# A change to a kernel

A Trainium2 kernel in raw Bass. Each change is traced through the code before it is run; then its result is given, and at the end why.

## The inputs

From the reference program:

~~~python
kernel_name = 'mk_prb_d1_jaxref_r8_83dc16'
~~~

The reference program's inputs, by name, type and shape:

~~~text
L0_attn_hidden_states: float32 [4, 1024, 256]
L0_attn_w_q: float32 [256, 256]
L0_attn_w_k: float32 [256, 256]
L0_attn_w_v: float32 [256, 256]
L0_attn_w_o: float32 [256, 256]
L0_attn_eg_w1: float32 [64, 256]
L0_attn_eg_b1: float32 [64]
L0_attn_eg_w2: float32 [1, 64]
L0_attn_eg_b2: float32 [1]
L0_attn_memory_gate: float32 [16]
L0_attn_fine_memories: float32 [4, 16, 16, 16]
L0_attn_fine_memory_norms: float32 [4, 16, 16]
L0_ffn_gate_weight: float32 [8, 256]
L0_ffn_w_gate: float32 [8, 176, 256]
L0_ffn_w_up: float32 [8, 176, 256]
L0_ffn_w_down: float32 [8, 256, 176]
L0_ffn_sw_gate: float32 [352, 256]
L0_ffn_sw_up: float32 [352, 256]
L0_ffn_sw_down: float32 [256, 352]
~~~

## The kernel

This version passes the check below. Parts that the changes do not touch are left out, as marked.

~~~python
import numpy as np
import concourse.bass as bass
from concourse import mybir
from contextlib import ExitStack
F32 = mybir.dt.float32
F32R = mybir.dt.float32r
BF16 = mybir.dt.bfloat16
I32 = mybir.dt.int32
ALU = mybir.AluOpType
ACT = mybir.ActivationFunctionType
AX = mybir.AxisListType
P = 128
B, SEQ, H = 4, 1024, 256
T = B * SEQ
NTA = T // P
NT = SEQ // P
NS = 2
ST = SEQ // NS
TS = ST // P
KC = H // P
NH, HD, NM = 16, 16, 4
HH = NH // KC
HE = HD + 1
E, F, FS = 8, 176, 352
TOP = 2
FC = F // 2
G1 = H // 4
EPS = 1e-6
LN_EPS = 1e-5
NP = NH // 2
PP = NP // KC
MV = NM * (HD + 1) + HE
WN = 2 * HD + 2 * (NM + 1)
SF = (P, P, FS - 2 * P)
SF_ORDER = (2, 0, 1)
NBLK = TOP * T // P + E - 1
UNROLL = 4
SLOTS = -(-(NBLK + 1) // UNROLL) * UNROLL
NI = SLOTS + 8
WUP = KC * E * 2 * F
WQKV = KC * 3 * H
W_PIECE, Q_PIECE = WUP // B, WQKV // B
D_PIECE = E * 2 * H // B
def places(nc, scope):
    def sb(name, shape, dt=F32):
        return scope.enter_context(nc.sbuf_tensor(name, shape, dt))
    def bank(name):
        return scope.enter_context(nc.psum_tensor(name, [P, 512], F32))
    def sem(name):
        return scope.enter_context(nc.semaphore(name))
    return sb, bank, sem
def three(pe, out, a, b, start, stop):
    pe.matmul(out, a[0], b[0], start=start, stop=False)
    pe.matmul(out, a[0], b[1], start=False, stop=False)
    return pe.matmul(out, a[1], b[0], start=False, stop=stop)
def chain(eng, done, before=0):
    links = [0]
    def link(ins):
        links[0] += 1
        ins.then_inc(done, 1)
        eng.wait_ge(done, before + links[0])
    return link, links
TOKEN_LINKS = 15
def tokens_phase(nc, d, c, w):
    with ExitStack() as scope:
        sb, bank, sem = places(nc, scope)
# ... lines 67 to 98 left out
        def carve(buffer, n, m=None):
            size = n * (m or 1)
            part = old[buffer][:, taken[buffer]:taken[buffer] + size]
            taken[buffer] += size
            return part if m is None else part.rearrange("p (n m) -> p n m", m=m)
# ... lines 104 to 133 left out
        POOL_LINKS = 3
        NB = NS * len(SF)
# ... lines 136 to 158 left out
            def tokens(u, index):
                sp.dma_start(x_in[u][:, :, :], x_tok[bass.ds(index, 1), :, :, :]
                             .rearrange("b p t c -> p (b t) c")).then_inc(s_x[u], 16)
# ... lines 162 to 197 left out
        def _(pe):
# ... lines 199 to 202 left out
            with pe.Fori(0, B // 2) as it:
                for u in range(2):
                    b = it * 2 + (2 + u)
                    for s in range(NS):
                        pe.wait_ge(s_xn, b * NT + (s + 1) * TS)
                        for kc in range(KC):
# ... lines 209 to 216 left out
                            mm.then_inc(s_xT, 1)
                    def hidden(k):
                        s, f = k // len(SF), SF_ORDER[k % len(SF)]
                        sup = slice(s * ST, (s + 1) * ST)
# ... lines 221 to 238 left out
                    def logits(s):
                        pe.wait_ge(s_silu, b * NB + s * len(SF) + 1)
                        pe.wait_ge(s_xl, b * NS * KC + KC + s + 1)
                        if s:
                            pe.wait_ge(s_lg, b * NS + s)
                        for j in range(TS):
                            mm = pe.matmul(ps_a[s][:, j * E:(j + 1) * E],
                                           logitT[SF[2]:SF[2] + E, j * P:(j + 1) * P],
                                           c["ident"][SF[2]:SF[2] + E, SF[2]:SF[2] + E],
                                           start=True, stop=True)
                        mm.then_inc(s_lgT, 1)
                    def down(s):
                        pe.wait_ge(s_hl, b * NB + (s + 1) * len(SF))
                        for j in range(TS):
                            if j % 2 == 0:
                                pe.wait_ge(s_base, b * 2 * NS + 2 * s + j // 2 - 1)
                            for f in range(len(SF)):
                                mm = three(pe, ps_y[j // 2][:, (j % 2) * H:(j % 2 + 1) * H],
                                           [hT[i][0:SF[f], f, j * P:(j + 1) * P] for i in range(2)],
                                           [sd[i][0:SF[f], f, :] for i in range(2)],
                                           f == 0, f == len(SF) - 1)
                            if j % 2:
                                mm.then_inc(s_y, 1)
# ... lines 262 to 289 left out
            def normed(b, u, stored):
                act.wait_ge(s_rstd, b + 1)
                act.wait_ge(s_xst[u], stored)
                for t in range(NT):
                    act.activation(xn[u][:, t, :], x_in[u][:, t, :], ACT.Identity,
                                   bias=shift[:, t:t + 1], scale=rstd[:, t:t + 1]).then_inc(s_xn, 1)
# ... lines 296 to 305 left out
                    def silu_of(k):
                        s, f = k // len(SF), SF_ORDER[k % len(SF)]
                        act.wait_ge(s_g, b * NB + k + 1)
                        act.wait_ge(s_gu, b * NB + k - 1)
                        ins = act.activation(silu[0:SF[f], k % 2, :], ps_g[k % 2][0:SF[f], :], ACT.Silu)
                        if f == 2:
                            act.wait_ge(s_lgT, b * NS + s)
                            ins = act.activation(logitT[SF[2]:SF[2] + E, :],
                                                 ps_g[k % 2][SF[2]:SF[2] + E, :], ACT.Copy)
                        ins.then_inc(s_silu, 1)
                    def high(k):
                        s, f = k // len(SF), SF_ORDER[k % len(SF)]
                        act.wait_ge(s_gu, b * NB + k + 1)
                        act.wait_ge(s_y, b * 2 * NS + 2 * s)
                        act.activation(hT[0][0:SF[f], f, :], hf[0:SF[f], k % 2, :], ACT.Copy).then_inc(s_hh, 1)
                    def logits_out(s):
                        act.wait_ge(s_lgT, b * NS + s + 1)
                        act.wait_ge(s_slot, b)
                        act.activation(logit[:, s * TS:(s + 1) * TS, :],
                                       ps_a[s][:, 0:TS * E].rearrange("p (t e) -> p t e", e=E),
                                       ACT.Copy).then_inc(s_lg, 1)
# ... lines 327 to 356 left out
            def norm_stats(b, u, loaded):
                dve.wait_ge(s_x[u], loaded)
                dve.wait_ge(s_xn, b * NT)
                for t in range(NT):
                    ins = dve.bn_stats(stats[:, t, :], x_in[u][:, t, :])
                ins.then_inc(s_st, 1)
                dve.wait_ge(s_st, b + 1)
                dve.memset(tick[:, :], 0.0)
                for t in range(NT):
                    ins = dve.bn_aggr(meanvar[:, t, :], stats[:, t, :])
                ins.then_inc(s_mv, 1)
            norm_stats(2, 0, 32)
            dve.wait_ge(c["s_load"], c["n_load"] * 16)
            dve.tensor_copy(before_bf[:, :], c["before"][:, :]).then_inc(s_pro, 1)
# ... lines 371 to 383 left out
                    def rows_of(k):
                        f = SF_ORDER[k % len(SF)]
                        dve.wait_ge(s_silu, b * NB + k + 1)
                        dve.wait_ge(s_u, b * NB + k + 1)
                        dve.wait_ge(s_hl, b * NB + k - 1)
                        dve.tensor_tensor(hf[0:SF[f], k % 2, :], ps_u[k % 2][0:SF[f], :],
                                          silu[0:SF[f], k % 2, :], ALU.mult).then_inc(s_gu, 1)
                    def low(k):
                        f = SF_ORDER[k % len(SF)]
                        dve.wait_ge(s_hh, b * NB + k + 1)
                        dve.tensor_tensor(hT[1][0:SF[f], f, :], hf[0:SF[f], k % 2, :],
                                          hT[0][0:SF[f], f, :].bitcast(F32), ALU.subtract).then_inc(s_hl, 1)
                    def residual(s):
                        for j in range(2):
                            dve.wait_ge(s_y, b * 2 * NS + 2 * s + j + 1)
                            dve.wait_ge(s_bst[s], b * 16)
                            t = s * TS + 2 * j
                            dve.tensor_tensor(base_sb[:, s, 2 * j:2 * j + 2, :],
                                              ps_y[j][:, :].rearrange("p (t n) -> p t n", n=H),
                                              x_in[u][:, t:t + 2, :], ALU.add).then_inc(s_base, 1)
# ... lines 404 to 419 left out
                    def over_experts(x):
                        return x.unsqueeze(2).broadcast_to([P, NT, E])
# ... lines 422 to 468 left out
            def per_block(x):
                return x.unsqueeze(1).broadcast_to([P, NI, E])
# ... lines 471 to 525 left out
            def scale_and_shift(b):
                link, links = chain(pool, s_pool, b * POOL_LINKS)
                pool.wait_ge(s_mv, b + 1)
                link(pool.tensor_tensor(varp[:, :], meanvar[:, :, 1], ln_eps[:, :], ALU.add))
                link(pool.tensor_tensor(rstd[:, :], varp[:, :], half_neg[:, :], ALU.pow))
                link(pool.tensor_tensor(shift[:, :], meanvar[:, :, 0], neg[:, :], ALU.mult))
                pool.tensor_tensor(shift[:, :], shift[:, :], rstd[:, :], ALU.mult).then_inc(s_rstd, 1)
# ... lines 533 to 548 left out
TABLE_LINKS = 0
def experts_phase(nc, d, c, w):
    with ExitStack() as scope:
        sb, bank, sem = places(nc, scope)
# ... lines 553 to 578 left out
        def _(sp):
            def numbers(j, buf):
                at = sp.value_load(c["start"][0:1, j], min_val=0, max_val=E * T - P)
                sp.dma_start(g_i[buf][:, :], d["lists"][bass.ds(at, P), :]).then_inc(s_gi[buf], 16)
# ... lines 583 to 587 left out
            with sp.Fori(0, SLOTS // UNROLL) as it:
                for u in range(UNROLL):
                    n = it * UNROLL + (u + 4)
                    q = u % 2
                    sp.wait_ge(s_ga[(u + 2) % UNROLL], it * 16 + (16 if u < 2 else 32))
                    numbers(bass.ds(n + 2, 1), (u + 2) % UNROLL)
                    sp.wait_ge(s_y, n - 1)
# ... lines 595 to 599 left out
            for q in range(2):
                sp.wait_ge(s_yst[q], 16 + 8 * SLOTS + (16 if q == 0 else 0))
            for i in range(UNROLL):
                sp.wait_ge(s_gi[i], 16 * (SLOTS // UNROLL + 1 + (i < 2)))
        @block.tensor
        def _(pe):
            def transposed(j_buf, q):
                for kc in range(KC):
                    mm = pe.transpose(ps_x[q][:, kc * P:(kc + 1) * P], xg[j_buf][:, kc * P:(kc + 1) * P],
                                      c["ident"][:, :])
                mm.then_inc(s_xT, 1)
# ... lines 611 to 614 left out
            def down(at_dn, n, q):
                pe.wait_ge(s_hl, n - 1)
                pe.wait_ge(s_y, n - 3)
                for f in range(2):
                    cols = bass.ds(at_dn + f * H, H)
                    mm = three(pe, ps_y[q][:, 0:H], [hb[q][i][:, f, :] for i in range(2)],
                               [w["wd"][i][:, cols] for i in range(2)], f == 0, f == 1)
                mm.then_inc(s_dn, 1)
            with pe.Fori(0, SLOTS // UNROLL) as it:
                word = pe.value_load(c["pack"][0:1, bass.ds(it, 1)], min_val=0, max_val=E ** (UNROLL + 2) - 1)
                def columns(j):
                    expert = word // E ** (j + 2) % E
                    return expert * (2 * F), expert * (2 * H)
                at = [columns(-2), columns(-1), columns(0)]
                for u in range(UNROLL):
# ... lines 630 to 639 left out
                    if u < UNROLL - 1:
                        at.append(columns(u + 1))
                    pe.wait_ge(s_ga[(u + 2) % UNROLL], it * 16 + (16 if u < 2 else 32))
                    transposed((u + 2) % UNROLL, q)
                    down(at_dn, n, q)
# ... lines 645 to 654 left out
            def high_tokens(q):
                act.activation(xb[q][0][:, :, :], ps_x[q][:, 0:H].rearrange("p (k n) -> p k n", k=KC),
                               ACT.Copy).then_inc(s_xh, 1)
# ... lines 658 to 686 left out
            def result(n, q, stored):
                dve.wait_ge(s_dn, n - 1)
                dve.wait_ge(s_yst[q], stored)
                dve.tensor_copy(y_sb[q][:, :], ps_y[q][:, 0:H]).then_inc(s_y, 1)
# ... lines 691 to 707 left out
        def _(pool):
# ... lines 709 to 712 left out
            def fetch(buf, seen, loaded):
                pool.wait_ge(s_gi[buf], loaded)
                pool.wait_ge(s_tick, seen - 1)
                pool.tensor_tensor(tick_e[:, :], c["lane"][:, :], c["lane"][:, :],
                                   ALU.add).then_inc(s_tick, 1)
                pool.indirect_dma_start(xg[buf][:, :], None, d["xn"],
                                        bass.IndirectOffsetOnAxis(ap=g_i[buf][:, :], axis=0)
                                        ).then_inc(s_ga[buf], 16)
# ... lines 721 to 724 left out
            with pool.Fori(0, SLOTS // UNROLL) as it:
                for u in range(UNROLL):
                    n = it * UNROLL + (u + 4)
                    pool.wait_ge(s_xT, n + 2)
                    fetch((u + 1) % UNROLL, n + 6, it * 16 + (32 if u < UNROLL - 1 else 48))
            for i in range(UNROLL):
                pool.wait_ge(s_ga[i], 16 * (SLOTS // UNROLL + 1 + (i < 1)))
def attention_order():
    fill = {t: [] for t in range(NT)}
    fill[0] = [("k", 0, 1, 0), ("split", 0, 1, 0), ("v", 0, 4, 0)]
    fill[1] = [("k", 0, 1, 1), None, ("v", 0, 5, 0)]
    fill[2] = [("split", 0, 1, 1), None, ("v", 0, 6, 0)]
    fill[3] = [None, None, ("v", 0, 7, 0)]
    fill[4] = [("xT", 1, 0, 0), ("xT", 1, 0, 1), ("q", 1, 0, 0), ("q", 1, 0, 1)]
    fill[5] = [("k", 1, 0, 0), ("split", 1, 0, 0), ("k", 1, 0, 1)]
    fill[6] = [("split", 1, 0, 1), ("v", 1, 0, 0), ("v", 1, 1, 0)]
    fill[7] = [("v", 1, 2, 0), ("v", 1, 3, 0)]
    order = [("norms", 0, 0, 0)]
    for t in range(NT):
        more = fill[t] + [None] * 4
        order += [("scores", 0, t, 0), ("scores", 0, t, 1)]
        if t:
            order.append(("fine", 0, t - 1, 0))
        else:
            order.append(("mean", 0, 0, 0))
        order += [("coarseT", 0, t, 0), ("scores", 0, t, 2), ("scores", 0, t, 3)]
        if t:
            order.append(("fine", 0, t - 1, 1))
        order += [("hidden", 0, t, 0), more[0], ("keys", 0, t, 0)]
        if t > 1:
            order.append(("oproj", 0, t - 2, 0))
        if t < NT - 1:
            order.append(("norms", 0, t + 1, 0))
        if t == 0:
            order.append(("weights", 0, 0, 0))
        order += [more[1], ("local", 0, t, 0), more[2], ("gate", 0, t, 0)]
        if t < NT - 1:
            order.append(("state", 0, t, 0))
        order.append(more[3])
        if t:
            order.append(("outT", 0, t - 1, 0))
    last = NT - 1
    order += [("xT", 1, 1, 0), ("fine", 0, last, 0), ("xT", 1, 1, 1), ("fine", 0, last, 1),
              ("oproj", 0, last - 1, 0), ("q", 1, 1, 0), ("q", 1, 1, 1), ("outT", 0, last, 0),
              ("oproj", 0, last, 0)]
    return [x for x in order if x]
ATT_ORDER = attention_order()
NR = 8
RING = [x for x in ATT_ORDER if x[0] not in ("weights", "split")]
TURN = {use: n for n, use in enumerate(RING)}
def attention_phase(nc, d, c, w):
    with ExitStack() as scope:
        sb, bank_, sem = places(nc, scope)
        x_in = sb("xn_in", [P, NT, H])
        xT = [sb(f"a_xT{i}", [P, KC, ST], F32R) for i in range(2)]
        sqT, skT = sb("sqT", [P, KC, SEQ]), sb("skT", [P, KC, SEQ])
        v1 = sb("v1", [P, NT, NH, HE])
        keep, gate = sb("keep", [P, NH]), sb("gate_s", [P, NH])
        half_b2 = sb("half_b2", [P, 1])
        ones = sb("ones", [P, P])
        q_st = sb("q_st", [P, NP, SEQ], F32R)
        k_st = sb("k_st", [P, NP, SEQ], F32R)
        parts = {what: [sb(f"{what}_part{i}", [P, KC, ST], F32R) for i in range(2)] for what in ("q", "k")}
        mem = sb("mem_all", [P, NP, MV])
        mem_part = [sb(f"mem_part{i}", [P, NP, MV], F32R) for i in range(2)]
        fine_st = sb("fine_st", [P, NP, NM, 2, HD], F32R)
        coarse_st = sb("coarse_st", [P, NP, WN], F32R)
        norm_bd = sb("norm_bd", [P, KC, PP, NM, 2])
        alive = sb("alive", [P, NM + 1])
        nsum = sb("nsum", [P, NM + 1])
        elu_e, elu_r = sb("elu_e", [P, 2, ST]), sb("elu_r", [P, 2, ST])
        qsum, qtot, qmean = sb("qsum", [P, KC, NS]), sb("qtot", [P, KC]), sb("qmean", [P, KC, P])
        mw, mw_m = sb("mw", [P, NP, NM, 2]), sb("mw_m", [P, 2, NP, 2])
        probs = sb("probs", [P, 4, 4, P])
        k_tok = sb("k_tok", [P, H])
        state, kvm = sb("state", [P, KC, HH * HE]), sb("kvm", [P, KC, HH * HE])
        den = sb("den", [P, NH])
        rn_of = [sb(f"rn{q}", [P, NP, NM + 1, 2]) for q in range(2)]
        local, coarseT = sb("local", [P, H]), sb("coarseT", [P, KC, P])
        coarse_of = [sb(f"coarse{q}", [P, H]) for q in range(2)]
        hid, e_t = sb("hid", [G1, P]), sb("e_t", [P, 3])
        coef, coef_c = sb("coef", [P, NP, NM, 2]), sb("coef_c", [P, NH])
        rest = sb("rest", [P, H])
        prod, part = sb("prod", [P, NP, NM, 2 * HD]), sb("part", [P, NP, 2, 2 * HD])
        att = sb("att", [P, H])
        attT = [sb(f"attT{q}", [P, KC, P]) for q in range(2)]
        from_b, cw_b = sb("from_b", [P, TOP, NT], I32), sb("cw_b", [P, TOP, NT])
        yg = [sb(f"yg{i}", [P, TOP, H]) for i in range(4)]
        tick_a = sb("tick_a", [P, 1])
        total = sb("total", [P, NT, H])
        low_rows = probs[:, :, :, :].rearrange("p a b c -> p (a b c)")[:, 0:NP * MV]
        ring = [bank_(f"a_ring{i}") for i in range(NR)]
        s_gexp, s_nsum, s_pro, s_ones, s_pdve = (
            sem("a_gexp"), sem("a_nsum"), sem("a_pro"), sem("a_ones"), sem("a_pdve"))
        s_dve, s_pool = sem("a_dve"), sem("a_pool")
        s_tick, s_qtot = sem("a_tick"), sem("a_qtot")
        s_ga = [sem(f"a_ga{i}") for i in range(4)]
        s_x, s_bx, s_out, s_fb, s_yc, s_ysum, s_sum = (
            sem("a_x"), sem("a_bx"), sem("a_out"), sem("a_fb"), sem("a_yc"), sem("a_ysum"),
            sem("a_sum"))
        ready = {name: sem(f"a_ps_{name}") for name in
                 ("xT", "q", "v", "mean", "k", "norms", "keys", "scores", "outT", "coarseT",
                  "hidden", "local", "gate", "state", "fine", "oproj")}
        s_xh, s_xl, s_v = sem("a_xh"), sem("a_xl"), sem("a_v")
        s_elu, s_elu_used, s_sq, s_sk = sem("a_elu"), sem("a_elu_used"), sem("a_sq"), sem("a_sk")
        s_ph, s_pl, s_st = ({what: sem(f"a_{n}_{what}") for what in ("q", "k")} for n in ("ph", "pl", "st"))
        s_mem, s_mh, s_zero = sem("a_mem"), sem("a_mh"), sem("a_zero")
        s_qmean, s_mean, s_mx, s_mexp = sem("a_qmean"), sem("a_mean"), sem("a_mx"), sem("a_mexp")
        s_ktok, s_probs, s_kvm, s_state, s_local = (
            sem("a_ktok"), sem("a_probs"), sem("a_kvm"), sem("a_state"), sem("a_local"))
        s_coarse, s_coarseT, s_hid, s_e, s_prod = (
            sem("a_coarse"), sem("a_coarseT"), sem("a_hid"), sem("a_e"), sem("a_prod"))
        s_rest, s_att, s_attT = sem("a_rest"), sem("a_att"), sem("a_attT")
        DVE_LINKS, POOL_LINKS = 78, 25
# ... lines 839 to 845 left out
        STACKED = 16 * 3 * NP
        per_batch += [(s_ph[what], NS) for what in "qk"] + [(s_pl[what], NS) for what in "qk"]
        per_batch += [(s_st[what], NS * STACKED) for what in "qk"]
        stage_times = {
            "xT": NS * KC, "q": NS * KC, "v": NT, "mean": 1, "k": NS * KC, "norms": NT, "keys": NT,
            "scores": 4 * NT, "outT": NT, "coarseT": NT, "hidden": NT, "local": NT, "gate": NT,
            "state": NT - 1, "fine": KC * NT, "oproj": NT}
        per_batch += [(ready[name], n) for name, n in stage_times.items()]
        elus = [(x[0], x[2], x[3]) for x in ATT_ORDER if x[0] in ("q", "k") and x[1] == 1]
        elus += [(x[0], x[2], x[3]) for x in ATT_ORDER if x[0] in ("q", "k") and x[1] == 0]
        elu_turn = {x: i for i, x in enumerate(elus)}
        last_reader = {
            "xT": s_xl, "q": s_elu, "k": s_elu, "v": s_v, "mean": s_mean, "norms": s_coarse,
            "keys": s_ktok, "scores": s_probs, "outT": s_attT, "coarseT": s_coarseT, "hidden": s_hid,
            "local": s_local, "gate": s_e, "state": s_kvm, "fine": s_prod, "oproj": s_sum}
        def nth(name, n, j):
            return {"xT": n * KC + j, "q": n * KC + j, "k": n * KC + j, "scores": 4 * n + j,
                    "fine": KC * n + j}.get(name, n) + 1
        def read_count(b, name, n, j):
            if name in ("q", "k"):
                return b * len(elus) + elu_turn[(name, n, j)] + 1
            return b * stage_times[name] + nth(name, n, j)
        def bank(name, n, j):
            return ring[[TURN[x] for x in RING if x[0] == name and x[2:] == (n, j)][0] % NR]
        def use_bank(pe, b, item, items):
            n = TURN[item]
            before = [(k, b) for k in range(n - NR, -1, -NR)]
            k = n + NR * ((len(RING) - 1 - n) // NR)
            before += [(k, b - 1)]
            while k - NR > n:
                k -= NR
                before += [(k, b - 1)]
            for k, bb in before:
                name, off, m, j = RING[k]
                if bb is b and RING[k] not in items:
                    continue
                at = read_count(bb + off, name, m, j)
                if not isinstance(at, int) or at > 0:
                    pe.wait_ge(last_reader[name], at)
                break
            return ring[n % NR]
        x_src = d["xn"].rearrange("(b t p) c -> b p t c", t=NT, p=P)
        base_src = d["base"].rearrange("(b t p) c -> b p t c", t=NT, p=P)
        out_v = d["out"].rearrange("(b s t p) c -> b s p t c", s=NS, t=TS, p=P)
        first = [x for x in ATT_ORDER if x[1] == 1]
        final = [x for x in ATT_ORDER if x[1] == 0]
        def over_batches(eng, walk):
            walk(0, first)
            with eng.Fori(1, B) as b:
                walk(b, ATT_ORDER)
            walk(B, final)
        block = scope.enter_context(nc.Block())
        @block.sync
        def _(sp):
            def fetch(b):
                sp.dma_start(x_in[:, :, :], x_src[bass.ds(b - 1, 1), :, :, :].rearrange("b p t c -> p (b t) c")
                             ).then_inc(s_x, 16)
            def stack(what, b, s):
                to = {"q": q_st, "k": k_st}[what]
                sp.wait_ge(s_pl[what], b * NS + s + 1)
                sp.wait_ge(ready["fine"], (b - 1) * KC * NT + (s + 1) * KC * TS)
                for g in range(PP):
                    for r in range(2):
                        for slot, i in enumerate((0, 1, 0) if what == "q" else (0, 0, 1)):
                            sp.dma_start(to[64 * r + HD * slot:64 * r + HD * (slot + 1), g:NP:PP,
                                            s * ST:(s + 1) * ST].bitcast(F32),
                                         parts[what][i][(2 * g + r) * HD:(2 * g + r + 1) * HD, :, :].bitcast(F32)
                                         ).then_inc(s_st[what], 16)
            def rest_of(b, more):
                sp.wait_ge(s_out, b * 16 * NS)
                sp.dma_start(total[:, :, :], base_src[bass.ds(b - 1, 1), :, :, :]
# ... lines 917 to 934 left out
            sp.wait_ge(s_zero, 2)
            for what in "qk":
                stack(what, 1, 0)
            with sp.Fori(1, B) as b:
                rest_of(b, True)
            rest_of(B, False)
            sp.wait_ge(s_out, (B + 1) * NS * 16)
        @block.tensor
        def _(pe):
            pe.wait_ge(s_ones, 1)
            for m in range(KC):
                mm = pe.matmul(ring[NR - 1][:, 0:NM], ones[:, :], c["norms"][:, m, :],
                               start=(m == 0), stop=(m == KC - 1))
            mm.then_inc(s_nsum, 1)
            pe.wait_ge(s_pro, 1)
            def walk(b, items):
                for item in items:
                    what, off, n, j = item
                    if what in ("weights", "split"):
                        continue
                    bb, t = b + off, n
                    tok = slice(t * P, (t + 1) * P)
                    ps = use_bank(pe, b, item, items)
                    if what == "xT":
                        pe.wait_ge(s_x, bb * 16 + 16)
                        for i in range(TS):
                            mm = pe.transpose(ps[:, i * P:(i + 1) * P],
                                              x_in[:, n * TS + i, j * P:(j + 1) * P], c["ident"][:, :])
                    elif what in ("q", "k"):
                        pe.wait_ge(s_xl, bb * NS * KC + (n + 1) * KC)
                        for kc in range(KC):
                            at = kc * 3 * H + (what == "k") * H + j * P
                            mm = three(pe, ps[:, :], [w["wqkv"][i][:, at:at + P] for i in range(2)],
                                       [xT[i][:, kc, :] for i in range(2)],
                                       kc == 0, kc == KC - 1)
                    elif what == "v":
                        pe.wait_ge(s_xl, bb * NS * KC + (t // TS + 1) * KC)
                        for kc in range(KC):
# ... lines 973 to 989 left out
                    elif what == "scores":
                        pe.wait_ge(s_st["k"], b * NS * STACKED + (t // TS + 1) * STACKED)
                        rows = slice(64 * (j % 2), 64 * (j % 2) + 3 * HD)
                        for i in range(PP):
                            g = (j // 2) * PP + i
                            mm = pe.matmul(ps[:, i * P:(i + 1) * P], k_st[rows, g, tok], q_st[rows, g, tok],
                                           start=True, stop=True)
                    elif what == "outT":
                        pe.wait_ge(s_att, b * NT + t + 1)
                        for m in range(KC):
                            mm = pe.transpose(ps[:, m * P:(m + 1) * P], att[:, m * P:(m + 1) * P], c["ident"][:, :])
                    elif what == "oproj":
                        pe.wait_ge(s_attT, b * NT + t + 1)
                        for m in range(KC):
                            mm = pe.matmul(ps[:, 0:H], attT[t % 2][:, m, :], c["wo"][:, m, :],
                                           start=(m == 0), stop=(m == KC - 1))
                    elif what == "coarseT":
                        pe.wait_ge(s_coarse, b * NT + t + 1)
                        for m in range(KC):
                            mm = pe.transpose(ps[:, m * P:(m + 1) * P], coarse_of[t % 2][:, m * P:(m + 1) * P],
                                              c["ident"][:, :])
                    elif what == "hidden":
                        pe.wait_ge(s_coarseT, b * NT + t + 1)
                        for m in range(KC):
                            mm = pe.matmul(ps[0:G1, 0:P], c["w1"][:, m, :], coarseT[:, m, :],
                                           start=(m == 0), stop=(m == KC - 1))
                    elif what == "local":
                        pe.wait_ge(s_v, b * NT + t + 1)
                        if t:
                            pe.wait_ge(s_state, b * (NT - 1) + t)
                            for m in range(KC):
                                pe.matmul(ps[:, m * HH * HE:(m + 1) * HH * HE], sqT[:, m, tok], state[:, m, :],
                                          start=(m == 0), stop=False)
                        for g in range(4):
                            pe.wait_ge(s_probs, b * NT * 4 + t * 4 + g + 1)
                            for i in range(4):
                                h = 2 * ((g // 2) * PP + i) + g % 2
                                mm = pe.matmul(ps[:, h * HE:(h + 1) * HE], probs[:, g, i, :], v1[:, t, h, :],
                                               start=(t == 0 and g == 0 and i == 0), stop=(g == 3 and i == 3))
                    elif what == "gate":
                        pe.wait_ge(s_hid, b * NT + t + 1)
                        mm = pe.matmul(ps[:, 0:1], hid[:, :], c["w2"][:, :], start=True, stop=True)
                    elif what == "state":
                        pe.wait_ge(s_ktok, b * NT + t + 1)
                        for m in range(KC):
                            mm = pe.matmul(ps[:, m * HH * HE:(m + 1) * HH * HE], k_tok[:, m * P:(m + 1) * P],
                                           v1[:, t, m * HH:(m + 1) * HH, :], start=True, stop=True)
                    elif what == "fine":
                        for i in range(PP):
                            g = j * PP + i
                            mm = pe.matmul(ps[:, i * P:(i + 1) * P], q_st[:, g, tok], fine_st[:, g, :, :, :],
                                           start=True, stop=True)
                    mm.then_inc(ready[what], 1)
            over_batches(pe, walk)
        @block.scalar
        def _(act):
            act.activation(keep[:, :], c["gate"][:, :], ACT.Exp, scale=-1.0).then_inc(s_gexp, 1)
            act.wait_ge(s_pro, 1)
            def walk(b, items):
                for what, off, n, j in items:
                    bb, t = b + off, n
                    if what == "split":
                        name = "qk"[j]
                        act.wait_ge({"q": s_sq, "k": s_sk}[name], bb * NS * KC + (n + 1) * KC)
                        act.wait_ge(s_st[name], (bb * NS + n) * STACKED)
                        act.activation(parts[name][0][:, :, :],
                                       {"q": sqT, "k": skT}[name][:, :, n * ST:(n + 1) * ST],
                                       ACT.Copy).then_inc(s_ph[name], 1)
                        continue
                    if what not in ("xT", "q", "k", "v", "keys", "outT", "coarseT", "hidden", "gate", "mean"):
                        continue
                    if what == "outT":
                        act.wait_ge(s_fb, b + 1)
                        act.wait_ge(s_ga[t % 4], (b - 1) * 32 * TOP + 16 * TOP * (t // 4 + 1))
                        for k in range(TOP):
                            ins = act.activation(yg[t % 4][:, k, :], yg[t % 4][:, k, :], ACT.Copy,
                                                 scale=cw_b[:, k, t:t + 1])
                        ins.then_inc(s_yc, 1)
                    ps = bank(what, n, j)
                    act.wait_ge(s_mx if what == "mean" else ready[what],
                                b + 1 if what == "mean" else bb * stage_times[what] + nth(what, n, j))
                    if what == "xT":
                        act.wait_ge(ready["v"], bb * NT + n * TS)
                        act.activation(xT[0][:, j, :], ps[:, :], ACT.Copy).then_inc(s_xh, 1)
                    elif what in ("q", "k"):
                        i = elu_turn[(what, n, j)]
                        act.wait_ge(s_elu_used, bb * len(elus) + i - 1)
                        act.activation(elu_e[:, i % 2, :], ps[:, :], ACT.Exp)
                        act.activation(elu_r[:, i % 2, :], ps[:, :], ACT.Relu).then_inc(s_elu, 1)
                    elif what == "v":
                        act.activation(v1[:, t, :, 0:HD], ps[:, 0:H].rearrange("p (h e) -> p h e", e=HD),
                                       ACT.Copy).then_inc(s_v, 1)
                    elif what == "mean":
                        act.activation(mw[:, :, :, :], mw[:, :, :, :], ACT.Exp).then_inc(s_mexp, 1)
                    elif what == "keys":
                        act.wait_ge(ready["state"], b * (NT - 1) + t)
                        act.activation(k_tok[:, :], ps[:, 0:H], ACT.Copy).then_inc(s_ktok, 1)
                    elif what == "outT":
                        act.wait_ge(ready["oproj"], b * NT + t - 1)
                        act.activation(attT[t % 2][:, :, :], ps[:, 0:H].rearrange("p (k n) -> p k n", k=KC),
                                       ACT.Copy).then_inc(s_attT, 1)
                    elif what == "coarseT":
                        act.wait_ge(ready["hidden"], b * NT + t)
                        act.activation(coarseT[:, :, :], ps[:, 0:H].rearrange("p (k n) -> p k n", k=KC),
                                       ACT.Copy).then_inc(s_coarseT, 1)
                    elif what == "hidden":
                        act.wait_ge(ready["gate"], b * NT + t)
                        act.activation(hid[:, :], ps[0:G1, 0:P], ACT.Relu, bias=c["b1"][:, 0:1]).then_inc(s_hid, 1)
                    elif what == "gate":
                        act.wait_ge(s_rest, b * NT + t)
                        act.activation(e_t[:, 0:1], ps[:, 0:1], ACT.Tanh,
                                       bias=half_b2[:, 0:1], scale=0.5).then_inc(s_e, 1)
            over_batches(act, walk)
        @block.vector
        def _(dve):
# ... lines 1105 to 1128 left out
            for r in range(2):
# ... lines 1130 to 1132 left out
                for to, a, z in ((fine_st[:, :, :, r, :], 0, NM * HD),
                                 (coarse_st[:, :, r * HD:(r + 1) * HD], NM * (HD + 1), MV - 1)):
                    shape = (lambda x: x[:, :, a:z].rearrange("p g (n e) -> p g n e", e=HD)) if a == 0 else (
                        lambda x: x[:, :, a:z])
                    dve.tensor_tensor(to, shape(hi), shape(lo), ALU.add)
                of_norms = coarse_st[:, :, 2 * HD:WN].rearrange("p g (n r) -> p g n r", r=2)
                dve.tensor_tensor(of_norms[:, :, 0:NM, r], hi[:, :, NM * HD:NM * (HD + 1)],
                                  lo[:, :, NM * HD:NM * (HD + 1)], ALU.add)
                link(dve.tensor_tensor(of_norms[:, :, NM, r], hi[:, :, MV - 1], lo[:, :, MV - 1], ALU.add))
            dve.wait_ge(s_nsum, 1)
            link(dve.tensor_copy(nsum[:, 0:NM], ring[NR - 1][:, 0:NM]))
            link(dve.tensor_reduce(nsum[:, NM:NM + 1], nsum[:, 0:NM], AX.X, ALU.add))
            dve.tensor_scalar(alive[:, :], nsum[:, :], EPS, None, ALU.is_ge).then_inc(s_pro, 1)
            dve.wait_ge(s_pro, 1)
            def walk(b, items):
                link, links = chain(dve, s_dve, b * DVE_LINKS)
                for what, off, n, j in items:
                    bb, t = b + off, n
                    if what in ("v", "coarseT", "keys", "hidden", "outT"):
                        continue
                    if what == "split":
                        name = "qk"[j]
                        dve.wait_ge(s_ph[name], bb * NS + n + 1)
                        dve.tensor_tensor(parts[name][1][:, :, :],
                                          {"q": sqT, "k": skT}[name][:, :, n * ST:(n + 1) * ST],
                                          parts[name][0][:, :, :].bitcast(F32), ALU.subtract
                                          ).then_inc(s_pl[name], 1)
                        continue
                    ps = bank(what, n, j) if what != "weights" else None
                    rn, coarse = rn_of[t % 2], coarse_of[t % 2]
                    if what == "xT":
                        dve.wait_ge(s_xh, bb * NS * KC + n * KC + j + 1)
                        dve.tensor_tensor(xT[1][:, j, :], ps[:, :], xT[0][:, j, :].bitcast(F32),
                                          ALU.subtract).then_inc(s_xl, 1)
# ... lines 1167 to 1187 left out
                    elif what == "mean":
                        by_memory = mw[:, :, :, :].rearrange("p g n r -> p g r n")
                        dve.wait_ge(ready["mean"], b + 1)
                        dve.tensor_copy(mw[:, :, :, :].rearrange("p g n r -> p (g n r)"),
                                        ps[:, 0:KC * NM * HH]).then_inc(s_mean, 1)
                        dve.wait_ge(s_mean, b + 1)
                        link(dve.tensor_reduce(mw_m[:, 0, :, :], by_memory, AX.X, ALU.max))
# ... lines 1195 to 1209 left out
                    elif what == "norms":
                        dve.wait_ge(ready["norms"], b * NT + t + 1)
                        both = ps[:, 0:NP * WN].rearrange("p (g w) -> p g w", g=NP)
                        link(dve.tensor_scalar(rn[:, :, :, :].rearrange("p g n r -> p g (n r)"),
                                               both[:, :, 2 * HD:], EPS, None, ALU.max))
                        link(dve.reciprocal(rn[:, :, :, :], rn[:, :, :, :]))
                        link(dve.tensor_scalar(rn[:, :, NM, :], rn[:, :, NM, :], alive[:, NM:NM + 1],
                                               None, ALU.mult))
                        dve.wait_ge(ready["coarseT"], b * NT + t - 1)
                        dve.wait_ge(s_rest, b * NT + t - 1)
                        dve.tensor_tensor(coarse[:, :].rearrange("p (g r e) -> p g r e", r=2, e=HD),
# ... lines 1221 to 1223 left out
                    elif what == "scores":
                        dve.wait_ge(ready["scores"], b * 4 * NT + 4 * t + j + 1)
                        dve.wait_ge(ready["local"], b * NT + t)
                        dve.tensor_tensor(probs[:, j, :, :], ps[:, :].rearrange("p (h i) -> p h i", i=P),
                                          c["causal"][:, :].unsqueeze(1).broadcast_to([P, 4, P]),
                                          ALU.mult).then_inc(s_probs, 1)
                    elif what == "local":
                        heads = ps[:, 0:NH * HE].rearrange("p (h e) -> p h e", e=HE)
                        dve.wait_ge(ready["local"], b * NT + t + 1)
                        link(dve.tensor_scalar(den[:, :], heads[:, :, HD], EPS, None, ALU.max))
                        link(dve.reciprocal(den[:, :], den[:, :]))
                        link(dve.tensor_tensor(den[:, :], den[:, :], keep[:, :], ALU.mult))
                        dve.tensor_tensor(local[:, :].rearrange("p (h e) -> p h e", e=HD), heads[:, :, 0:HD],
                                          den[:, :].unsqueeze(2).broadcast_to([P, NH, HD]),
                                          ALU.mult).then_inc(s_local, 1)
                    elif what == "gate":
                        dve.wait_ge(s_e, b * NT + t + 1)
# ... lines 1241 to 1248 left out
                        link(dve.tensor_tensor(rest[:, :].rearrange("p (h e) -> p h e", e=HD),
                                               coarse[:, :].rearrange("p (h e) -> p h e", e=HD),
                                               coef_c[:, :].unsqueeze(2).broadcast_to([P, NH, HD]), ALU.mult))
                        dve.wait_ge(s_local, b * NT + t + 1)
                        dve.tensor_tensor(rest[:, :], rest[:, :], local[:, :], ALU.add).then_inc(s_rest, 1)
                    elif what == "state":
                        dve.wait_ge(ready["state"], b * (NT - 1) + t + 1)
                        kv = kvm if t else state
                        if t == 0:
                            dve.wait_ge(ready["local"], b * NT)
                        else:
                            dve.wait_ge(ready["local"], b * NT + t + 1)
                        ins = dve.tensor_tensor(kv[:, :, :].rearrange("p k (h e) -> p k h e", e=HE),
                                                ps[:, 0:KC * HH * HE].rearrange("p (k h e) -> p k h e", k=KC, e=HE),
# ... lines 1263 to 1266 left out
                        if t:
                            dve.tensor_tensor(state[:, :, :], state[:, :, :], kvm[:, :, :],
                                              ALU.add).then_inc(s_state, 1)
                        else:
                            dve.sem_inc(s_state, 1)
                    elif what == "fine":
# ... lines 1273 to 1276 left out
                        dve.tensor_tensor(prod[:, half, :, :].rearrange("p g n (r e) -> p (g n r) e", e=HD),
                                          ps[:, :].rearrange("p (m e) -> p m e", e=HD),
                                          coef[:, half, :, :].rearrange("p g n r -> p (g n r)").unsqueeze(2)
                                          .broadcast_to([P, PP * NM * 2, HD]), ALU.mult).then_inc(s_prod, 1)
                    elif what == "oproj":
                        dve.wait_ge(ready["oproj"], b * NT + t + 1)
# ... lines 1283 to 1287 left out
        def _(pool):
            for signal, count in per_batch + [(s_elu_used, 2 * NS * KC)]:
                pool.sem_inc(signal, count)
            for r in range(2):
                pool.memset(q_st[64 * r + 2 * HD:64 * (r + 1), :, :].bitcast(F32), 0.0).then_inc(s_zero, 1)
                pool.wait_ge(s_zero, r + 1)
            def walk(b, items):
                if items is first:
                    return
                link, links = chain(pool, s_pool, b * POOL_LINKS)
                for i in range(4):
                    pool.wait_ge(s_ga[i], (b - 1) * 32 * TOP)
                pool.wait_ge(s_yc, b * NT)
                link(pool.tensor_copy(from_b[:, :, :], c["from"][:, :, bass.ds((b - 1) * NT, NT)]))
                pool.tensor_copy(cw_b[:, :, :], c["cw"][:, :, bass.ds((b - 1) * NT, NT)]).then_inc(s_fb, 1)
                def fetch(t):
                    pool.wait_ge(s_tick, b * NT + t)
                    pool.tensor_tensor(tick_a[:, :], c["lane"][:, :], c["lane"][:, :],
                                       ALU.add).then_inc(s_tick, 1)
                    for k in range(TOP):
                        pool.indirect_dma_start(
                            yg[t % 4][:, k, :], None, d["grouped_y"],
                            bass.IndirectOffsetOnAxis(ap=from_b[:, k, t:t + 1], axis=0)).then_inc(s_ga[t % 4], 16)
                pool.wait_ge(s_ysum, b * NT)
                for t in range(4):
                    fetch(t)
                for what, _, t, j in [x for x in items if x[1] == 0]:
                    if what == "outT":
                        pool.wait_ge(s_bx, b * 16 + 16)
                        pool.wait_ge(s_yc, b * NT + t + 1)
                        link(pool.tensor_tensor(yg[t % 4][:, 0, :], yg[t % 4][:, 0, :], yg[t % 4][:, 1, :], ALU.add))
                        pool.tensor_tensor(total[:, t, :], total[:, t, :], yg[t % 4][:, 0, :],
                                           ALU.add).then_inc(s_ysum, 1)
                        if t < 4:
                            pool.wait_ge(s_ysum, b * NT + t + 1)
                            fetch(t + 4)
                    elif what == "fine" and j == KC - 1:
                        pool.wait_ge(s_prod, b * KC * NT + KC * (t + 1))
                        pool.wait_ge(s_rest, b * NT + t + 1)
                        link(pool.tensor_tensor(part[:, :, :, :], prod[:, :, 0:2, :], prod[:, :, 2:4, :], ALU.add))
                        pool.wait_ge(ready["outT"], b * NT + t)
                        link(pool.tensor_tensor(att[:, :].rearrange("p (g n) -> p g n", g=NP),
                                                part[:, :, 0, :], part[:, :, 1, :], ALU.add))
                        pool.tensor_tensor(att[:, :], att[:, :], rest[:, :], ALU.add).then_inc(s_att, 1)
                assert links[0] == POOL_LINKS, links[0]
# ... lines 1333 to 1360 left out
def kernel(**inputs):
# ... lines 1362 to 1365 left out
    def chunks(x):
        return np.stack([x[k * P:(k + 1) * P] for k in range(KC)], 1)
    def stacked(x):
        x = x.reshape(NP, 2, 1, HD, -1).transpose(1, 2, 3, 0, 4)
        return np.broadcast_to(x, (2, 4, HD, NP, x.shape[-1])).reshape(P, -1)
# ... lines 1371 to 1404 left out
    d = {k: nc.dram_tensor("in_" + k, v.shape, mybir.dt.from_np(v.dtype), kind="ExternalInput").ap()
         for k, v in arrays.items()}
    d["lists"] = nc.dram_tensor("d_lists", (E * T, 1), I32, kind="Internal").ap()
    for name, rows in (("xn", T), ("base", T), ("grouped_y", (SLOTS + 1) * P)):
        d[name] = nc.dram_tensor("d_" + name, (rows, H), F32, kind="Internal").ap()
    d["out"] = nc.dram_tensor("out", (T, H), F32, kind="ExternalOutput").ap()
# ... lines 1411 to 1413 left out
OUTPUTS=['out']
~~~

## The check

Each version is built for the chip and then run in the instruction-level simulator with its race detector on. The run must end, and the outputs must be finite and agree with the reference within bounds. A version can fail by a data race, a semaphore race, a deadlock, NaN or inf, wrong values, a read of memory that it has not written, or a refusal by the build. The simulator fills memory that was never written with NaN and refuses most reads of bytes that still belong to an earlier tile. The race detector takes semaphore waits and drains, with what follows from them, as order. Queue order serves between TensorE's matmuls and transposes, except in the row-tile case below; on another engine it does not order a compute instruction's write after an earlier compute instruction's read, whatever the distance. It also counts as data races, when nothing orders them, two engines on one PSUM bank and 32-partition quadrant, reads included; two matmuls from different row tiles of one tiling mode into one bank and quadrant; and two Pool instructions in which different Q7 cores both read or both write the same 16 partitions, the cores being counted from each operand's start partition. A wait on an engine's compute instruction covers its earlier compute instructions. Most reads of SBUF or PSUM bytes last written under another tensor's name are refused, padding included.

## Change 1, to the kernel above

~~~diff
--- before.py
+++ after.py
@@ -747,14 +747,15 @@
             order.append(("fine", 0, t - 1, 0))
         else:
             order.append(("mean", 0, 0, 0))
-        order += [("coarseT", 0, t, 0), ("scores", 0, t, 2), ("scores", 0, t, 3)]
+        order += [("coarseT", 0, t, 0), ("scores", 0, t, 2), ("heads", 0, t, 0), ("scores", 0, t, 3)]
         if t:
             order.append(("fine", 0, t - 1, 1))
-        order += [("hidden", 0, t, 0), more[0], ("keys", 0, t, 0)]
+        order += [("heads", 0, t, 1), ("hidden", 0, t, 0), more[0]]
+        if t < NT - 1:
+            order.append(("norms", 0, t + 1, 0))
+        order += [("heads", 0, t, 2), ("keys", 0, t, 0)]
         if t > 1:
             order.append(("oproj", 0, t - 2, 0))
-        if t < NT - 1:
-            order.append(("norms", 0, t + 1, 0))
         if t == 0:
             order.append(("weights", 0, 0, 0))
         order += [more[1], ("local", 0, t, 0), more[2], ("gate", 0, t, 0)]
@@ -769,8 +770,8 @@
               ("oproj", 0, last, 0)]
     return [x for x in order if x]
 ATT_ORDER = attention_order()
-NR = 8
-RING = [x for x in ATT_ORDER if x[0] not in ("weights", "split")]
+NR = 7
+RING = [x for x in ATT_ORDER if x[0] not in ("weights", "split", "heads", "local")]
 TURN = {use: n for n, use in enumerate(RING)}
 def attention_phase(nc, d, c, w):
     with ExitStack() as scope:
@@ -813,7 +814,7 @@
         tick_a = sb("tick_a", [P, 1])
         total = sb("total", [P, NT, H])
         low_rows = probs[:, :, :, :].rearrange("p a b c -> p (a b c)")[:, 0:NP * MV]
-        ring = [bank_(f"a_ring{i}") for i in range(NR)]
+        ring, ps_local = [bank_(f"a_ring{i}") for i in range(NR)], bank_("a_local")
         s_gexp, s_nsum, s_pro, s_ones, s_pdve = (
             sem("a_gexp"), sem("a_nsum"), sem("a_pro"), sem("a_ones"), sem("a_pdve"))
         s_dve, s_pool = sem("a_dve"), sem("a_pool")
@@ -866,6 +867,8 @@
                 return b * len(elus) + elu_turn[(name, n, j)] + 1
             return b * stage_times[name] + nth(name, n, j)
         def bank(name, n, j):
+            if name == "local":
+                return ps_local
             return ring[[TURN[x] for x in RING if x[0] == name and x[2:] == (n, j)][0] % NR]
         def use_bank(pe, b, item, items):
             n = TURN[item]
@@ -947,6 +950,21 @@
                                start=(m == 0), stop=(m == KC - 1))
             mm.then_inc(s_nsum, 1)
             pe.wait_ge(s_pro, 1)
+            def local_heads(b, t, g):
+                ps = bank("local", t, 0)
+                if g == 0:
+                    pe.wait_ge(s_v, b * NT + t + 1)
+                    if t:
+                        pe.wait_ge(s_state, b * (NT - 1) + t)
+                        for m in range(KC):
+                            pe.matmul(ps[:, m * HH * HE:(m + 1) * HH * HE], sqT[:, m, t * P:(t + 1) * P],
+                                      state[:, m, :], start=(m == 0), stop=False)
+                pe.wait_ge(s_probs, b * NT * 4 + t * 4 + g + 1)
+                for i in range(4):
+                    h = 2 * ((g // 2) * PP + i) + g % 2
+                    mm = pe.matmul(ps[:, h * HE:(h + 1) * HE], probs[:, g, i, :], v1[:, t, h, :],
+                                   start=(t == 0 and g == 0 and i == 0), stop=(g == 3 and i == 3))
+                return mm
             def walk(b, items):
                 for item in items:
                     what, off, n, j = item
@@ -954,7 +972,12 @@
                         continue
                     bb, t = b + off, n
                     tok = slice(t * P, (t + 1) * P)
-                    ps = use_bank(pe, b, item, items)
+                    if what == "heads":
+                        if j == 0:
+                            pe.wait_ge(s_local, b * NT + n)
+                        local_heads(b, n, j)
+                        continue
+                    ps = use_bank(pe, b, item, items) if what != "local" else bank("local", n, 0)
                     if what == "xT":
                         pe.wait_ge(s_x, bb * 16 + 16)
                         for i in range(TS):
@@ -1014,18 +1037,7 @@
                             mm = pe.matmul(ps[0:G1, 0:P], c["w1"][:, m, :], coarseT[:, m, :],
                                            start=(m == 0), stop=(m == KC - 1))
                     elif what == "local":
-                        pe.wait_ge(s_v, b * NT + t + 1)
-                        if t:
-                            pe.wait_ge(s_state, b * (NT - 1) + t)
-                            for m in range(KC):
-                                pe.matmul(ps[:, m * HH * HE:(m + 1) * HH * HE], sqT[:, m, tok], state[:, m, :],
-                                          start=(m == 0), stop=False)
-                        for g in range(4):
-                            pe.wait_ge(s_probs, b * NT * 4 + t * 4 + g + 1)
-                            for i in range(4):
-                                h = 2 * ((g // 2) * PP + i) + g % 2
-                                mm = pe.matmul(ps[:, h * HE:(h + 1) * HE], probs[:, g, i, :], v1[:, t, h, :],
-                                               start=(t == 0 and g == 0 and i == 0), stop=(g == 3 and i == 3))
+                        mm = local_heads(b, t, 3)
                     elif what == "gate":
                         pe.wait_ge(s_hid, b * NT + t + 1)
                         mm = pe.matmul(ps[:, 0:1], hid[:, :], c["w2"][:, :], start=True, stop=True)
@@ -1148,7 +1160,7 @@
                 link, links = chain(dve, s_dve, b * DVE_LINKS)
                 for what, off, n, j in items:
                     bb, t = b + off, n
-                    if what in ("v", "coarseT", "keys", "hidden", "outT"):
+                    if what in ("v", "coarseT", "keys", "hidden", "outT", "heads"):
                         continue
                     if what == "split":
                         name = "qk"[j]
~~~

### Trace

1. The diff, in order.
- `attention_order`: adds `("heads", 0, t, 0..2)` and moves `norms` of t+1 ahead of `keys` and `oproj`.
- `NR` 8 to 7; `RING` drops "heads" and "local". `ring` has 7 banks, and `ps_local` is a new bank "a_local".
- `bank` returns `ps_local` for "local".
- PE: `local_heads(b, t, g)` holds the old matmuls. "heads" calls g = 0, 1, 2 after a wait on `s_local`; "local" calls g = 3 and increments `ready["local"]`.
- DVE skips "heads".

2. Other walkers of the list. ACT continues on every name outside its tuple except "split", and "heads" is outside it. Pool acts only on "outT" and "fine". SP does not walk the list. Heads items have off = 0, so `first` has none and `final` has all. `per_batch` and `stage_times` gain nothing; `ready["local"]` still rises once per t.

3. PSUM. 7 + 1 = 8 banks of 2 KiB, all that a partition has. The prologue uses `ring[NR - 1]` = ring[6]; DVE copies it under a link before `s_pro`, and PE waits for `s_pro` before any walk. Closed.

4. RING by hand. t=0: norms0 0, scores 1 and 2, mean 3, coarseT 4, scores 5 and 6, hidden 7, k 8, norms1 9, keys 10, v4 11, gate 12, state 13. Sizes per t: 14, 15, 15, 15, 18, 16, 16, 14, then a tail of 9; L = 132. Samples: hidden0 (7, bank 0) waits `s_coarse` of norms0; norms1 (9, bank 2) waits `s_probs` of item 2; keys0 (10, bank 3) waits `s_mean`; scores of t=1 (14, bank 0) wait `s_hid`. Each wait names the reader of the use 7 places earlier.

5. Could the first real batch miss a reader? Walk 0 runs only off = 1 items, yet walk 1's items 0 to 6 look at the last seven indices, 125 to 131, with b-1 = 0. Items 125 (xT 1,1,1), 128 and 129 (both q) are real and get real counts. Items 126 (fine), 127 (oproj6), 130 (outT7) and 131 (oproj7) did not run in walk 0, so their waits are met by Pool's initial increments. The real previous users include 123 = xT(1,1,0) under 130, 120 = v(1,3) under 127, and 117 = v(1,2) under 131.
These readers are covered elsewhere. PE's q(1,1,0) in walk 0 waits `s_xl` up to `(n + 1) * KC`, so both xT(1,1) subtractions on DVE are complete. DVE waited `s_xh`, which ACT raised after its v(1,2) and v(1,3) copies. A wait on a compute instruction covers earlier compute instructions of that engine, so all are ordered before walk 1. The `s_xl` wait closes this path.

6. The last walk. For b = B, absent off = 1 items meet `continue` and the search goes seven lower, or to batch B-1, where everything ran. Closed.

7. `ps_local` reuse. At t=1, b=1, heads 0 waits `s_local` >= 9, which only DVE's local(0) gives on top of the initial 8. At t=0 it waits for 8. The initial 8 is implied by DVE's printed wait `b * NT + t + 1` = 9 after its own single increment. DVE cannot add its first one before PE's local(0), which follows the heads, so no second increment can meet the wait. At b=2, t=0 the value 16 is local(7) of batch 1. DVE reads after `ready["local"]`.

8. has_written over a split group. The Trainium skill's PSUM page says a start matmul clears bits over the bank, later ones overwriting where clear and adding where set. t=0: head 0 starts, the other 15 heads find clear bits. t>0: m=0 starts on columns 0 to 135, m=1 overwrites 136 to 271, then 16 heads add. Intervening fine, hidden and norms starts are in ring banks, so none clears this bank. All 272 columns that DVE reads are written under the new name. Row-tile matmuls of scores never enter it.

9. Early operands. heads g waits `s_probs` to `t * 4 + g + 1`; DVE scores j comes earlier in the list. `v1[:, t]` has its `s_v` wait; v4 to v7 sit at t = 0 to 3 and v(1,0..3) at t = 6 and 7, with ACT's copy waiting a later PE matmul. `state` has its `s_state` wait. sqT: scores' `s_st["k"]` passes through SP and the DVE split, after the q writes. q(1,0,*) at t=4 rewrites columns 0 to 511 while heads read 512 onward.

10. Overwrites of what heads reads. DVE's next probs waits `ready["local"]` of t-1, a later PE instruction than its heads. State update t waits `ready["local"]` to t+1; at t=0 it waits for the previous batch's local 7. Closed.

11. Moved norms(t+1) on DVE. `rn_of[(t+1)%2]` is last read in gate t-1; the link on `rest` there completes before norms, so the earlier read is covered although the `s_rest` wait comes after the rn write. `coarse_of[(t+1)%2]` waits coarseT count t and `s_rest` count t, both of t-1. Gate t uses the other parity. `weights` works on the mean buffers in the printed parts; its body is left out. Link totals remain 78, since only order changes.

12. Moved norms on PE. Its waits are partly left out. norms(4) at t=3 needs q half 1, whose split is at t=0; both positions follow it. SP's q restack waits fine of its half, after every norms reading that half. Closed as far as printed.

13. Deadlock? PE's item n needs item n-7's reader. Readers walk the same list and wait on PE items no later than their own place: scores on local(t-1), keys on state(t-1), coarseT on hidden(t-1), state on local(t), Pool's att on outT(t-1). Heads 0 waits local(t-1) on DVE and state(t-1), both before scores t; heads 1 and 2 wait probs already reachable; local waits probs 3, ahead of norms(t+1) on DVE. Beside its own PE matmuls, norms(t+1) needs coarseT(t-1) and rest(t-1). At the batch edge norms0 waits fine71 of b-1 and item 5 waits oproj7 of b-1, whose Pool sums need base data already loaded. No cycle appears in printed lines.

14. Weighing: no fault found. The riskiest new access is PE's heads 0 start matmul into `ps_local` against DVE's read of the previous tile, closed by `pe.wait_ge(s_local, b * NT + n)`; next is the mod-7 ring at walk 1, closed by the `s_xl` wait of q(1,1,0). The left-out norms and fine waits keep a small doubt. The forecast is a pass.

Verdict before the run: it passes the check (chance of passing: 87 in 100).

### Result

The version passed the check.

## Why change 1 passed

A near version deadlocked:

~~~text
DeadlockException: Deadlock detected!
simulate(): machine quiescent with 5 timeline(s) still parked — deadlock:
  Core 0: PE waits for DVE, DVE waits for PE.
  The program has branches, so an instruction said to be still to come may never run.
  Core 0: PE is stuck at I-3694 (EventSemaphore, just before kernel.py:958): a_probs (Sem227) is 51 and must be >= 52. DVE I-5785 (TensorTensor, kernel.py:1237) adds 1 on each pass of its loop, and DVE is stuck in that loop at I-6206; 63 more instructions would add to it.
[cut]
~~~

From that version to this one:

~~~diff
--- before.py
+++ after.py
@@ -771,6 +771,6 @@
     return [x for x in order if x]
 ATT_ORDER = attention_order()
-NR = 8
-RING = [x for x in ATT_ORDER if x[0] not in ("weights", "split", "heads")]
+NR = 7
+RING = [x for x in ATT_ORDER if x[0] not in ("weights", "split", "heads", "local")]
 TURN = {use: n for n, use in enumerate(RING)}
 def attention_phase(nc, d, c, w):
@@ -815,5 +815,5 @@
         total = sb("total", [P, NT, H])
         low_rows = probs[:, :, :, :].rearrange("p a b c -> p (a b c)")[:, 0:NP * MV]
-        ring = [bank_(f"a_ring{i}") for i in range(NR)]
+        ring, ps_local = [bank_(f"a_ring{i}") for i in range(NR)], bank_("a_local")
         s_gexp, s_nsum, s_pro, s_ones, s_pdve = (
             sem("a_gexp"), sem("a_nsum"), sem("a_pro"), sem("a_ones"), sem("a_pdve"))
@@ -868,4 +868,6 @@
             return b * stage_times[name] + nth(name, n, j)
         def bank(name, n, j):
+            if name == "local":
+                return ps_local
             return ring[[TURN[x] for x in RING if x[0] == name and x[2:] == (n, j)][0] % NR]
         def use_bank(pe, b, item, items):
@@ -973,5 +975,5 @@
                     if what == "heads":
                         if j == 0:
-                            use_bank(pe, b, ("local", off, n, 0), items)
+                            pe.wait_ge(s_local, b * NT + n)
                         local_heads(b, n, j)
                         continue
~~~

The place where this could most easily have broken is the bank wait of the early heads. `heads` 0 stands before `("scores", 0, t, 3)`, while `local` stands after `keys`. The near version kept `local` in an 8-bank ring and called `use_bank(pe, b, ("local", off, n, 0), items)` at heads 0, so it waited for the reader of the use eight places before `local`'s own later turn.

Counted from each tile's first scores, `local` has offset 11 for t = 1 to 3, and eight back is coarseT, already issued. At t = 4 oproj and two xT items make it offset 13, and eight back is scores 3, which PE issues only after heads 0. Its count at b = 1 is 1·32 + 4·4 + 3 + 1 = 52. The message shows exactly that: "a_probs (Sem227) is 51 and must be >= 52". DVE is likely parked on `ready["scores"]` for that same item; the message does not name that wait.

Here `ps_local` is outside `RING`, and the only reuse wait is `pe.wait_ge(s_local, b * NT + n)`. It asks for the previous tile's DVE read, whose matmuls PE has already issued. The deciding rule comes from the code: PE runs its list in order, so a wait may depend only on earlier PE items.

The trace in hindsight. The forecast was right. Step 7 closed reuse of `ps_local` through `s_local`, and step 13 closed the cycle question with "Heads 0 waits local(t-1) on DVE". The recount agrees: `RING` holds 132 items, uses 120 and 117 precede 127 and 131, heads 0 waits for 9 at b = 1, t = 1, and the tile has 272 columns. Step 5 leaves out what really precedes 126, which is 105, v(1,1); the same `s_xl` chain covers it. Steps 11 and 12 rested on left-out lines (the gate body, `weights`, the PE norms waits), and steps 9 and 13 partly on left-out waits. The pass settles those doubts for the simulator only; a chip was not run.

To carry over. When part of an accumulation group is issued earlier than the ring turn its bank was counted at, check for every tile that the use whose reader it awaits is already issued on the same engine; extra fill items in one tile can move it past that point.
